# A change to a kernel

A Trainium2 kernel in Tile for eight cores. Each change is traced through the code before it is run; then its result is given, and at the end why.

## The inputs

From the reference program:

~~~python
kernel_name = 'mk_xattn_seq_d1_seqx_r4_e1c75d'
_drawn_inputs = setup_float32
def setup_float32(seed: int=0):
    np.random.seed(seed)
    _w = jnp.asarray
    def _rec_inputs():
        import jax
        import jax.numpy as jnp
        _rk = jax.random.key(0)
        x = -0.0002928 + 1 * jax.random.normal(jax.random.fold_in(_rk, 1), (128, 128, 256), jnp.float32)
        _lenS = 128 - jax.random.randint(jax.random.fold_in(_rk, 7), (128,), 0, max(1, 128 // 4) + 1, jnp.int32)
        _lenS2 = 128 - jax.random.randint(jax.random.fold_in(_rk, 8), (128,), 0, max(1, 128 // 4) + 1, jnp.int32)
        _ctx_1024P = jax.random.normal(jax.random.fold_in(_rk, 11), (128, 16, 256), jnp.float32)
        _ctx_1024c = jax.random.dirichlet(jax.random.fold_in(_rk, 511), 0.3 * jnp.ones((16,), jnp.float32), (128, 128))
        _ctx_1024t = jnp.einsum('bsk,bkd->bsd', _ctx_1024c, _ctx_1024P)
        _ctx_1024t = _ctx_1024t * jax.lax.rsqrt(jnp.mean(jnp.square(_ctx_1024t)) + 1e-12) * 0.953939
        ctx_1024 = -1.39393e-06 + 0.999914 * (_ctx_1024t + 0.3 * jax.random.normal(jax.random.fold_in(_rk, 611), (128, 128, 256), jnp.float32))
        return (x, ctx_1024)
    x, ctx_1024 = _rec_inputs()
    def _L0_xattn_setup():
        import jax, jax.numpy as jnp
        import numpy as np
        B, S, H, N_HEAD = (2, 512, 256, 16)
        NEG = float(-2 ** 32 + 1)
        EPS = 1e-08
        key = jax.random.key(0)
        ks = jax.random.split(key, 11)
        sc = 0.02
        return {'queries': jax.random.normal(ks[0], (B, S, H), dtype=jnp.float32), 'keys': jax.random.normal(ks[1], (B, S, H), dtype=jnp.float32), 'values': jax.random.normal(ks[2], (B, S, H), dtype=jnp.float32), 'Wq': jax.random.normal(ks[3], (H, H), dtype=jnp.float32) * sc, 'bq': jax.random.normal(ks[4], (H,), dtype=jnp.float32) * sc, 'Wk': jax.random.normal(ks[5], (H, H), dtype=jnp.float32) * sc, 'bk': jax.random.normal(ks[6], (H,), dtype=jnp.float32) * sc, 'Wv': jax.random.normal(ks[7], (H, H), dtype=jnp.float32) * sc, 'bv': jax.random.normal(ks[8], (H,), dtype=jnp.float32) * sc, 'Wo': jax.random.normal(ks[9], (H, H), dtype=jnp.float32) * sc, 'bo': jax.random.normal(ks[10], (H,), dtype=jnp.float32) * sc}
    _L0_xattn_all = _L0_xattn_setup()
    _L0_xattn_in = {k: v for k, v in _L0_xattn_all.items() if k in ('Wq', 'bq', 'Wk', 'bk', 'Wv', 'bv', 'Wo', 'bo')}
    del _L0_xattn_all
    return {'x': x, 'ctx_1024': ctx_1024, 'L0_xattn_Wq': _L0_xattn_in['Wq'], 'L0_xattn_bq': _L0_xattn_in['bq'], 'L0_xattn_Wk': _L0_xattn_in['Wk'], 'L0_xattn_bk': _L0_xattn_in['bk'], 'L0_xattn_Wv': _L0_xattn_in['Wv'], 'L0_xattn_bv': _L0_xattn_in['bv'], 'L0_xattn_Wo': _L0_xattn_in['Wo'], 'L0_xattn_bo': _L0_xattn_in['bo']}
def setup_float32(seed=0):
    import zlib
    import numpy as np
    out = dict(_drawn_inputs(seed))
    spreads = {}
    factors = {'ctx_1024': 3.093,
     'L0_xattn_Wq': 8.0,
     'L0_xattn_bq': 8.0,
     'L0_xattn_Wk': 8.0,
     'L0_xattn_bk': 49.5,
     'L0_xattn_Wv': 3.049,
     'L0_xattn_bv': 21.733,
     'L0_xattn_bo': 4.191}
    for name, (base, spread) in spreads.items():
        noise = np.random.default_rng([zlib.crc32(name.encode()), seed]).standard_normal(out[name].shape)
        drawn = base * np.exp(spread * noise) if base else spread * noise
        out[name] = jnp.asarray(drawn.astype(out[name].dtype))
    for name, factor in factors.items():
        out[name] = (out[name] * factor).astype(out[name].dtype)
    return out
def setup_inputs():
    return {k: jnp.asarray(v).astype(jnp.bfloat16) for k, v in setup_float32(0).items()}
~~~

## The kernel

This version passes the check below.

~~~python
import contextlib
from concourse import bass, mybir
from concourse.libnrt import (
    PhysicalAddress,
    get_dma_mask_from_physical,
    logical_to_physical_core_id,
)
from concourse.masks import make_identity
F32 = mybir.dt.float32
BF16 = mybir.dt.bfloat16
U32 = mybir.dt.uint32
ACT = mybir.ActivationFunctionType
ALU = mybir.AluOpType
NB = 16
NF = NB * 256 + NB
C0 = 76.0
NEG = -2.0 ** 32
RLO, RHI = 1e-35, 1e34
KS = 2.0 ** -103
PIECES = [(0, 4), (4, 6)] + [(i, i + 1) for i in range(6, 16)]
def input_shard_spec():
    return {}
def kernel(tc, ins, outs):
    nc = tc.nc
    x, ctx = ins["x"], ins["ctx_1024"]
    out = outs[0]
    with contextlib.ExitStack() as es, contextlib.ExitStack() as fast:
        cst = es.enter_context(tc.sbuf_pool(name="cst", bufs=1))
        big = es.enter_context(tc.sbuf_pool(name="big", bufs=1))
        wk = es.enter_context(tc.sbuf_pool(name="wk", bufs=2))
        wp = es.enter_context(tc.sbuf_pool(name="wp", bufs=8))
        pS = fast.enter_context(tc.psum_pool(name="pS", bufs=2))
        pR = fast.enter_context(tc.psum_pool(name="pR", bufs=2))
        pO = fast.enter_context(tc.psum_pool(name="pO", bufs=2))
        xs = big.tile([128, NB, 256], BF16, name="xs")
        Ta = big.tile([128, 2, 2, NB * 128], BF16, name="Ta")
        res = big.tile([128, NF], BF16, name="res")
        gat = big.tile([128, 7, NF], BF16, name="gat")
        nc.gpsimd.memset(gat[:, :, NB * 256:NF], 0.0)
        nc.gpsimd.memset(res[:, NB * 256:NF], 0.0)
        W = {n: cst.tile([128, 2, 256], BF16, name="w" + n) for n in ("Wk", "Wq", "Wv", "Wo")}
        def loadw(eng, n):
            eng.dma_start(out=W[n][:], in_=ins["L0_xattn_" + n].rearrange("(c p) f -> p c f", p=128))
        bcol = cst.tile([128, 3, 2], BF16, name="bcol")
        def loadb(eng, i, n):
            eng.dma_start(out=bcol[:, i, :], in_=ins["L0_xattn_" + n].rearrange("(c p) -> p c", p=128), allow_slow_non_contiguous=True)
        def loadx(rank, b0, b1):
            src = slice(rank * NB + b0, rank * NB + b1)
            nc.sync.dma_start(out=xs[:, b0:b1, :], in_=x[src].rearrange("b p f -> p b f"))
        def loadt(rank, p0, p1, i):
            src = slice(rank * NB + 2 * p0, rank * NB + 2 * p1)
            nc.sync.dma_start_transpose(out=Ta[:, i, :, p0 * 256:p1 * 256], in_=(ctx, x)[i][src].rearrange("b t f -> (b t) f"))
        bor = cst.tile([1, 256], BF16, name="bor")
        nbv = cst.tile([128, 256], BF16, name="nbv")
        for arm in tc.SwitchCoreId([mybir.EngineType.SP, mybir.EngineType.Activation], n=256):
            rank = arm.logical % 8
            loadb(nc.scalar, 0, "bq")
            loadw(nc.scalar, "Wq")
            loadt(rank, 0, 1, 1)
            loadw(nc.scalar, "Wk")
            loadt(rank, 0, 1, 0)
            loadb(nc.scalar, 1, "bk")
            nc.scalar.preload_act_table_set("natural_log_exp_and_others")
            loadt(rank, 1, 2, 0)
            loadt(rank, 1, 2, 1)
            loadw(nc.sync, "Wv")
            nc.sync.dma_start(out=nbv[:], in_=ins["L0_xattn_bv"][None, :].broadcast_to([128, 256]))
            loadw(nc.sync, "Wo")
            loadb(nc.sync, 2, "bv")
            nc.sync.dma_start(out=bor[:], in_=ins["L0_xattn_bo"][None, :])
            for p0, p1 in ((2, 4), (4, 6), (6, 8)):
                loadt(rank, p0, p1, 0)
                loadt(rank, p0, p1, 1)
                if p0 == 2:
                    loadx(rank, 0, 4)
            for b0 in (4, 8, 12):
                loadx(rank, b0, b0 + 4)
        wo = W["Wo"]
        mbias = cst.tile([128, 1], F32, name="mbias")
        nc.vector.memset(mbias[:], -C0)
        eps = cst.tile([128, 1], F32, name="eps")
        nc.vector.memset(eps[:], 1e-8)
        zero = cst.tile([128, 512], BF16, name="zero")
        nc.vector.memset(zero[:].bitcast(U32), 0)
        ident = cst.tile([128, 128], BF16, name="ident")
        make_identity(nc, ident[:])
        par = cst.tile([128, 2], F32, name="par")
        hm = cst.tile([128, 8, 16], F32, name="hm")
        nc.gpsimd.memset(hm[:], 0.0)
        nc.gpsimd.affine_select(hm[:], hm[:], pattern=[[16, 8], [1, 16]], compare_op=ALU.not_equal, fill=1.0, base=0, channel_multiplier=-1)
        Vx = []
        for i in range(3):
            v = cst.tile([128, 2, 16, 17], BF16, name=f"vx{i}")
            nc.gpsimd.memset(v[:, :, :, 16:17], 1.0)
            Vx.append(v)
        half = cst.tile([128, 4], F32, name="half")
        nc.gpsimd.memset(half[:], 0.5)
        one = cst.tile([128, 1], BF16, name="one")
        nc.gpsimd.memset(one[:], KS)
        fl = cst.tile([128, 16, 17], F32, name="fl")
        off = cst.tile([128, 16, 17], BF16, name="off")
        todo = cst.tile([1, 128], F32, name="todo")
        nbad = cst.tile([1, 1], F32, name="nbad")
        bad = cst.tile([1, 1], mybir.dt.int32, name="bad")
        e1 = cst.tile([128, 1], BF16, name="e1")
        nc.gpsimd.memset(e1[:], 1.0)
        tri = cst.tile([128, 4, 128], BF16, name="tri")
        nc.gpsimd.memset(tri[:], 0.0)
        nc.gpsimd.affine_select(tri[:], tri[:], pattern=[[0, 4], [1, 128]], compare_op=ALU.is_ge, fill=NEG, base=0, channel_multiplier=-1)
        bqf = cst.tile([128, 2], F32, name="bqf")
        bkf = cst.tile([128, 2], F32, name="bkf")
        Rall = cst.tile([128, 16, 17], F32, name="Rall")
        bY = cst.tile([128, 256], BF16, name="bY")
        e2 = cst.tile([128, 128], BF16, name="e2")
        nc.gpsimd.memset(bY[:], 0.0)
        nc.gpsimd.memset(e2[:], 0.0)
        nc.gpsimd.memset(e2[0:1], 1.0)
        nc.gpsimd.memset(e2[32:33], 1.0)
        bf = cst.tile([1, 256], F32, name="bf")
        bh = cst.tile([1, 256], F32, name="bh")
        def biasprep():
            pb = pR.tile([128, 512], F32, name="rot")
            for c in range(2):
                nc.tensor.matmul(pb[0:1, 0:256], lhsT=bcol[:, 2, c:c + 1], rhs=wo[:, c, :], start=c == 0, stop=c == 1)
            nc.vector.tensor_tensor(bf[:], pb[0:1, 0:256], bor[:], op=ALU.add)
        def bias_high():
            nc.vector.tensor_copy(bY[0:1, :], bf[:])
        def bias_rest():
            nc.vector.tensor_tensor(bh[:], bf[:], bY[0:1, :], op=ALU.subtract)
        def bias_low():
            nc.vector.tensor_copy(bY[32:33, :], bh[:])
        KT, QT, Qz, P, S, ps, On, OT, po, rrs, mvs, sds, st6s, yb = ({} for _ in range(14))
        def warm_pe(n):
            for i in range(n):
                w = pO.tile([128, 512], F32, name="po")
                nc.tensor.matmul(w[:, 0:256], lhsT=zero[:, 0:128], rhs=zero[:, 0:256], start=True, stop=True)
        def warm_rot(n):
            w = pR.tile([128, 2, 256], F32, name="rot")
            for i in range(n):
                nc.tensor.matmul(w[:, i % 2, :], lhsT=zero[:, 0:128], rhs=zero[:, 0:256], start=True, stop=True)
        def proj(p, i, w):
            ps[w, p] = a = pR.tile([128, 2, 256], F32, name="rot")
            for oc in range(2):
                oo = slice(oc * 128, (oc + 1) * 128)
                for ic in range(2):
                    nc.tensor.matmul(a[:, oc, :], lhsT=W[w][:, ic, oo], rhs=Ta[:, i, ic, p * 256:(p + 1) * 256], start=ic == 0, stop=ic == 1)
        def k_pe(p):
            proj(p, 0, "Wk")
        def q_pe(p):
            proj(p, 1, "Wq")
        def k_dve(p, oc=0):
            if p not in KT:
                KT[p] = wk.tile([128, 2, 256], BF16, name="KT", bufs=4)
            nc.vector.tensor_scalar(KT[p][:, oc, :], ps["Wk", p][:, oc, :], bkf[:, oc:oc + 1], 0.0, op0=ALU.add, op1=ALU.max)
        def q_relu(p):
            a = ps.pop(("Wq", p))
            QT[p] = wk.tile([128, 2, 256], BF16, name="QT")
            for oc in range(2):
                nc.scalar.activation(QT[p][:, oc, :], a[:, oc, :], ACT.Relu, bias=bqf[:, oc:oc + 1])
        def q_z(p):
            Qz[p] = wk.tile([128, 2, 2, 256], BF16, name="Qz", bufs=4)
            for s in range(2):
                nc.vector.tensor_scalar(Qz[p][:, s], QT[p][:], par[:, s:s + 1], None, op0=ALU.mult)
        def v_pe(p):
            ps["Wv", p] = a = pR.tile([128, 2, 256], F32, name="rot")
            for b in range(2):
                tb = slice((2 * p + b) * 128, (2 * p + b + 1) * 128)
                for ic in range(2):
                    nc.tensor.matmul(a[:, b, :], lhsT=Ta[:, 0, ic, tb], rhs=W["Wv"][:, ic, :], start=ic == 0, stop=ic == 1)
        def v_evac(p):
            a = ps.pop(("Wv", p))
            nb = nbv[:].rearrange("p (h d) -> p h d", d=16)[:, None, :, :].to_broadcast([128, 2, 16, 16])
            nc.vector.tensor_tensor(Vx[p % 3][:, :, :, 0:16], a[:].rearrange("p b (h d) -> p b h d", d=16), nb, op=ALU.max)
        def s_pe(e, mask=False, warm=0):
            B, hf = e // 2, e % 2
            p, tb = B // 2, slice((B % 2) * 128, (B % 2 + 1) * 128)
            S[e] = s_ = pS.tile([128, 2, 2, 2, 128], F32, name="st")
            for i in range(warm):
                nc.tensor.matmul(s_[:, i % 2, 0], lhsT=zero[:, 0:128], rhs=zero[:, 0:256], start=True, stop=True)
            if mask:
                for jj in range(2):
                    nc.tensor.matmul(s_[:, jj], lhsT=ident[:], rhs=tri[:], start=True, stop=False)
            for oc in range(2):
                for jj in range(2):
                    j = hf * 2 + jj
                    pr = slice(32 * j, 32 * j + 32)
                    nc.tensor.matmul(s_[:, jj, oc], lhsT=KT[p][pr, oc, tb], rhs=Qz[p][pr, :, oc, tb], start=not mask, stop=not mask or oc == 1)
        def exp(e, mask=True):
            P[e] = p = wp.tile([128, 2, 2, 2, 128], BF16, name="P")
            nc.scalar.activation(p[:], S.pop(e)[:], ACT.Exp, bias=mbias[:], scale=0.25)
            if mask:
                causal(e)
        def causal(e):
            pm = P[e][:].rearrange("p j o s q -> p (j o s) q")
            nc.gpsimd.affine_select(pm, pm, pattern=[[0, 8], [1, 128]], compare_op=ALU.is_ge, fill=0.0, base=0, channel_multiplier=-1)
        def po_of(B):
            if B not in po:
                po[B] = pO.tile([128, 512], F32, name="po") if B < 15 else pR.tile([128, 512], F32, name="rot")
            return po[B]
        def warm_po(B, n):
            for i in range(n):
                nc.tensor.matmul(po_of(B)[:, 0:256], lhsT=zero[:, 0:128], rhs=zero[:, 0:256], start=True, stop=True)
        def pv_pe(B):
            p, b = B // 2, B % 2
            o = po_of(B)
            for c in range(2):
                nc.tensor.matmul(o[:, 272:273], lhsT=KT[p][:, c, b * 128:(b + 1) * 128], rhs=one[:], start=c == 0, stop=c == 1)
            for hf in range(2):
                for oc in range(2):
                    for jj in range(2):
                        for s in range(2):
                            h = oc * 8 + (hf * 2 + jj) * 2 + s
                            nc.tensor.matmul(o[:, h:h + 257:16], lhsT=P[2 * B + hf][:, jj, oc, s, :], rhs=Vx[p % 3][:, b, h, :], start=True, stop=True)
        def o_recip(B):
            nc.vector.reciprocal(Rall[:, B], po[B][:, 256:273])
        def o_norm(B):
            On[B] = wk.tile([128, 16, 16], BF16, name="On")
            nc.vector.tensor_tensor(On[B][:], po[B][:, 0:256].rearrange("p (d h) -> p h d", h=16),
                                    Rall[:, B, 0:16].rearrange("p (h o) -> p h o", o=1).to_broadcast([128, 16, 16]), op=ALU.mult)
        def o_tr(B):
            pt = po[B][:, 288:416].bitcast(BF16).rearrange("p (c q) -> p c q", c=2)
            ob = On[B][:].rearrange("p h d -> p (h d)")
            for c in range(2):
                nc.tensor.transpose(pt[:, c, :], ob[:, c * 128:(c + 1) * 128], ident[:])
        def o_copy_dve(B):
            OT[B] = wk.tile([128, 2, 128], BF16, name="OT")
            nc.vector.tensor_copy(OT[B][:].bitcast(U32).rearrange("p c q -> p (c q)"), po[B][:, 288:416].bitcast(U32))
        def o_copy(B):
            OT[B] = wk.tile([128, 2, 128], BF16, name="OT")
            nc.scalar.copy(OT[B][:], po[B][:, 288:416].bitcast(BF16).rearrange("p (c q) -> p c q", c=2))
        def y_pe(B):
            nc.tensor.matmul(po[B][:, 0:256], lhsT=e2[:], rhs=bY[:], start=True, stop=False)
            for c in range(2):
                nc.tensor.matmul(po[B][:, 0:256], lhsT=OT[B][:, c, :], rhs=wo[:, c, :], start=False, stop=c == 1)
        def y_bias(B, pool, name, n):
            yb[B] = pool.tile([128, 512], F32, name=name)
            for i in range(n):
                nc.tensor.matmul(yb[B][:, 0:256], lhsT=e2[:], rhs=bY[:], start=True, stop=i < n - 1)
        def y_end(B):
            po[B] = yb.pop(B)
            for c in range(2):
                nc.tensor.matmul(po[B][:, 0:256], lhsT=OT[B][:, c, :], rhs=wo[:, c, :], start=False, stop=c == 1)
        def resid(B):
            rrs[B] = wk.tile([128, 256], BF16, name="rr", bufs=6)
            nc.vector.scalar_tensor_tensor(rrs[B][:], po.pop(B)[:, 0:256], 0.0, xs[:, B, :], op0=ALU.max, op1=ALU.add)
        def stats(B):
            if B % 2 == 0:
                mvs[B // 2] = wk.tile([128, 2, 2], F32, name="mv", bufs=4)
            st6s[B] = wk.tile([128, 6], F32, name="st6")
            nc.vector.bn_stats(st6s[B][:], rrs[B][:])
        def aggr(B):
            nc.vector.bn_aggr(mvs[B // 2][:, B % 2, :], st6s[B][:])
        def pow_(p, b0=0, b1=2):
            if b0 == 0:
                sds[p] = wk.tile([128, 2], F32, name="sd")
            nc.gpsimd.tensor_tensor(sds[p][:, b0:b1], mvs[p][:, b0:b1, 1], half[:, b0:b1], op=ALU.pow)
        def sd_eps(p, b0=0, b1=2):
            sd = sds[p]
            nc.vector.tensor_scalar(sd[:, b0:b1], sd[:, b0:b1], (256.0 / 255.0) ** 0.5, 1e-8, op0=ALU.mult, op1=ALU.add)
        def sd_inv(p, b0=0, b1=2):
            nc.vector.reciprocal(sds[p][:, b0:b1], sds[p][:, b0:b1])
        def sd_ln(B):
            p, b = B // 2, B % 2
            if b == 0:
                sds[p] = wk.tile([128, 2], F32, name="sd")
            nc.scalar.activation(sds[p][:, b:b + 1], mvs[p][:, b, 1:2], ACT.Ln, scale=256.0 / 255.0)
        def sd_exp(B):
            sd = sds[B // 2][:, B % 2:B % 2 + 1]
            nc.scalar.activation(sd, sd, ACT.Exp, scale=0.5)
        def sd_act(B):
            sd_ln(B)
            sd_exp(B)
        def inv_act(B):
            sd = sds[B // 2][:, B % 2:B % 2 + 1]
            nc.scalar.activation(sd, sd, ACT.Ln, bias=eps[:])
            nc.scalar.activation(sd, sd, ACT.Exp, scale=-1.0)
        def off_range(b0, b1):
            nc.gpsimd.tensor_scalar(fl[:, b0:b1], Rall[:, b0:b1], RLO, RHI, op0=ALU.max, op1=ALU.min)
            nc.gpsimd.tensor_tensor(off[:, b0:b1], fl[:, b0:b1], Rall[:, b0:b1], op=ALU.subtract)
        def sd_act_eps(B):
            sd = sds[B // 2][:, B % 2:B % 2 + 1]
            nc.vector.tensor_scalar(sd, sd, 1e-8, None, op0=ALU.add)
        def sd_act_inv(B):
            sd_inv(B // 2, B % 2, B % 2 + 1)
        def norm1(B):
            norm(B // 2, B % 2, B % 2 + 1)
        def norm(p, b0=0, b1=2):
            for b in range(b0, b1):
                nc.vector.tensor_scalar(res[:, (2 * p + b) * 256:(2 * p + b + 1) * 256], rrs[2 * p + b][:], mvs[p][:, b, 0:1], sds[p][:, b:b + 1], op0=ALU.subtract, op1=ALU.mult)
        def piece(end):
            for pi, (b0, b1) in enumerate(PIECES):
                if b1 == end:
                    send(tc, cc, pi, b0, b1, gat, res, out)
        def do(f, i, n, *more):
            if 0 <= i < n:
                f(i, *more)
        ENG = mybir.EngineType
        with tc.manual_schedule(engines={ENG.PE, ENG.Activation, ENG.DVE, ENG.Pool}), contextlib.ExitStack() as coll:
            last = 7
            warm_pe(13)
            nc.vector.tensor_reduce(par[:], hm[:].rearrange("p (m s) i -> p s m i", s=2), axis=mybir.AxisListType.XY, op=ALU.add)
            nc.vector.tensor_copy(bqf[:], bcol[:, 0, :])
            QT[0] = wk.tile([128, 2, 256], BF16, name="QT")
            KT[0] = wk.tile([128, 2, 256], BF16, name="KT", bufs=4)
            Qz[0] = wk.tile([128, 2, 2, 256], BF16, name="Qz", bufs=4)
            for i, w, dst, bias in ((1, "Wq", QT[0], bqf), (0, "Wk", KT[0], bkf)):
                for oc in range(2):
                    a = pR.tile([128, 512], F32, name="rot") if oc == 0 else pO.tile([128, 512], F32, name="po")
                    for ic in range(2):
                        nc.tensor.matmul(a[:, 0:256], lhsT=W[w][:, ic, oc * 128:(oc + 1) * 128], rhs=Ta[:, i, ic, 0:256], start=ic == 0, stop=ic == 1)
                    if i == 1 and oc == 1:
                        nc.vector.tensor_copy(bkf[:], bcol[:, 1, :])
                        nc.vector.tensor_scalar(dst[:, oc, :], a[:, 0:256], bias[:, oc:oc + 1], 0.0, op0=ALU.add, op1=ALU.max)
                    else:
                        nc.scalar.activation(dst[:, oc, :], a[:, 0:256], ACT.Relu, bias=bias[:, oc:oc + 1])
            for oc in range(2):
                for s in range(2):
                    nc.vector.tensor_scalar(Qz[0][:, s, oc], QT[0][:, oc, :], par[:, s:s + 1], None, op0=ALU.mult)
            s_pe(0, warm=3)
            exp(0)
            s_pe(1, warm=3)
            exp(1)
            warm_pe(2)
            k_pe(1)
            k_dve(1)
            k_dve(1, 1)
            q_pe(1)
            q_relu(1)
            nc.vector.tensor_scalar(nbv[:], nbv[:], -1.0, None, op0=ALU.mult)
            s_pe(2)
            exp(2)
            warm_pe(3)
            v_pe(0)
            q_z(1)
            v_evac(0)
            s_pe(3)
            exp(3)
            warm_pe(2)
            s_pe(4)
            exp(4)
            biasprep()
            s_pe(5)
            exp(5)
            v_pe(1)
            bias_high()
            pv_pe(0)
            v_evac(1)
            o_recip(0)
            s_pe(6)
            exp(6)
            o_norm(0)
            k_pe(2)
            k_dve(2)
            k_dve(2, 1)
            q_pe(2)
            q_relu(2)
            o_tr(0)
            bias_rest()
            bias_low()
            s_pe(7)
            o_copy(0)
            exp(7)
            pv_pe(1)
            q_z(2)
            for B in range(2, 13):
                m = B // 2
                odd = B % 2
                if B == 4:
                    cc = coll.enter_context(tc.collective(replica_groups=[list(range(8))], shared_outs=[gat[:]], sems=len(PIECES) + 1))
                e = 2 * B + 2
                do(o_recip, B - 1, 16)
                do(aggr, B - 3, 16)
                if not odd and m >= 2:
                    pow_(m - 2)
                    if m >= 4:
                        off_range(4 * m - 16, min(4 * m - 12, 11))
                do(o_norm, B - 1, 16)
                if odd and m >= 2:
                    norm(m - 2, 1, 2)
                if B > 2:
                    o_copy(B - 2)
                    if not odd:
                        do(q_relu, m + 1, 8)
                    s_pe(e)
                    exp(e)
                    s_pe(e + 1)
                    exp(e + 1)
                if odd and m >= 2:
                    piece(2 * m - 2)
                do(y_pe, B - 2, 16)
                if odd:
                    do(v_pe, m + 1, 8)
                    do(o_tr, B - 1, 16)
                    do(resid, B - 2, 16)
                    do(q_pe, m + 2, 8)
                    if m == 6:
                        warm_rot(4)
                    pv_pe(B)
                    do(stats, B - 2, 16)
                    do(v_evac, m + 1, 8)
                else:
                    do(k_pe, m + 2, 8)
                    if m == 6:
                        warm_rot(4)
                    do(resid, B - 2, 16)
                    do(o_tr, B - 1, 16)
                    if m > 1:
                        do(q_z, m + 1, 8)
                    if m >= 5:
                        warm_rot(4)
                    if m >= 2:
                        sd_eps(m - 2)
                    pv_pe(B)
                    do(stats, B - 2, 16)
                    if m >= 2:
                        sd_inv(m - 2)
                    do(k_dve, m + 2, 8)
                    do(k_dve, m + 2, 8, 1)
                    if m >= 2:
                        norm(m - 2, 0, 1)
                    if m >= 5:
                        piece(2 * m - 3)
            o_recip(12)
            aggr(10)
            o_norm(12)
            norm(4, 1, 2)
            piece(10)
            o_copy(11)
            s_pe(28)
            exp(28)
            s_pe(29)
            sd_act(10)
            exp(29)
            y_pe(11)
            v_pe(7)
            o_tr(12)
            resid(11)
            s_pe(30)
            exp(30, False)
            pv_pe(13)
            stats(11)
            o_copy_dve(12)
            sd_act_eps(10)
            v_evac(7)
            sd_act_inv(10)
            o_recip(13)
            norm1(10)
            piece(11)
            causal(30)
            aggr(11)
            sd_act(11)
            o_norm(13)
            y_pe(12)
            s_pe(31, True)
            exp(31, False)
            resid(12)
            o_tr(13)
            sd_act_eps(11)
            pv_pe(14)
            stats(12)
            o_copy_dve(13)
            sd_act_inv(11)
            aggr(12)
            sd_act(12)
            y_pe(13)
            inv_act(12)
            o_recip(14)
            norm1(11)
            piece(12)
            off_range(11, 15)
            o_norm(14)
            pv_pe(15)
            o_tr(14)
            y_bias(14, pR, "rot", 5)
            o_copy(14)
            resid(13)
            o_recip(15)
            stats(13)
            norm1(12)
            piece(13)
            aggr(13)
            o_norm(15)
            y_end(14)
            sd_ln(13)
            off_range(15, 16)
            o_tr(15)
            y_bias(15, pO, "po", 5)
            sd_exp(13)
            o_copy(15)
            resid(14)
            sd_act_eps(13)
            stats(14)
            sd_act_inv(13)
            aggr(14)
            sd_act(14)
            norm1(13)
            piece(14)
            y_end(15)
            pf = pR.tile([128, 512], F32, name="rot")
            for h in range(17):
                nc.tensor.matmul(pf[0:1, 0:16], lhsT=e1[:], rhs=off[:, :, h], start=h == 0, stop=h == 16)
            resid(15)
            sd_act_eps(14)
            stats(15)
            sd_act_inv(14)
            aggr(15)
            sd_act(15)
            norm1(14)
            piece(15)
            nc.vector.tensor_scalar(res[0:1, NB * 256:NF], pf[0:1, 0:16], 0.0, None, op0=ALU.not_equal)
            sd_act_eps(15)
            sd_act_inv(15)
            norm1(15)
            piece(16)
            nc.vector.tensor_copy(todo[:, 0:NB], res[0:1, NB * 256:NF])
            nc.vector.tensor_copy(todo[:, NB:128].rearrange("p (r b) -> p r b", b=NB), gat[0:1, :, NB * 256:NF])
            nc.vector.tensor_reduce(nbad[:], todo[:], axis=mybir.AxisListType.X, op=ALU.add)
            nc.vector.tensor_copy(bad[:], nbad[:])
        fast.close()
        n = nc.values_load(bad[:], min_val=0, max_val=128)
        with tc.If(n != 0):
            exact(tc, ins, out, W, ident, hm, bcol, nbv, bor, todo, n)
def send(tc, cc, pi, b0, b1, gat, res, out):
    nc = tc.nc
    total = 3 * 16 + 4 * 8
    ov = out.rearrange("(r b) p f -> r p b f", b=NB)
    sl = slice(b0 * 256, NF if b1 == NB else b1 * 256)
    for arm in tc.SwitchCoreId([mybir.EngineType.Pool, mybir.EngineType.SP], n=256):
        rank = arm.logical % 8
        if rank == 0:
            nc.sync.dma_start(out=ov[0][:, b0:b1, :], in_=res[:, b0 * 256:b1 * 256].rearrange("p (b f) -> p b f", f=256))
            if pi == 0:
                cc.wait_entry_barrier(synchronizes=[gat[:, :, sl]])
            cc.wait_inc(cc.sems[pi], total, acquire=[gat[:, :, sl]])
            for b in range(b0, b1):
                nc.sync.dma_start(out=ov[1:8, :, b, :].rearrange("r p f -> p r f"), in_=gat[:, :, b * 256:b * 256 + 256])
        else:
            node = arm.node_id_4
            dst = logical_to_physical_core_id(arm.logical - rank, node & 1, trn_type="TRN2")
            src = int(arm) % 128
            pa = PhysicalAddress.from_phys(dst)
            mask = get_dma_mask_from_physical(src, dst)
            cc.remote_dma(gat[:, rank - 1, sl], res[:, sl], remote_sem=cc.sems[pi], local_sem=cc.sems[len(PIECES)],
                          pid=pa.pnc, routing_id=pa.rid, dma_engine_mask=mask)
            if pi == len(PIECES) - 1:
                cc.wait_inc(cc.sems[len(PIECES)], len(PIECES) * bin(mask).count("1"), acquire_for_writing=[res[:]], block_collective=True)
def exact(tc, ins, out, W, ident, hm, bcol, nbv, bor, todo, n):
    nc = tc.nc
    with (tc.sbuf_pool(name="fs", bufs=1) as fs, tc.psum_pool(name="fp", bufs=1) as fp):
        def sb(shape, dt, name):
            return fs.tile(shape, dt, name="f_" + name)
        def psum(shape, dt, name):
            return fp.tile(shape, dt, name="f_" + name)
        h8 = sb([128, 8], F32, "h8")
        nc.vector.tensor_reduce(h8[:], hm[:], axis=mybir.AxisListType.X, op=ALU.add)
        bf = sb([128, 2, 2], F32, "bf")
        nc.vector.tensor_copy(bf[:], bcol[:, 0:2, :])
        one = sb([128, 128], BF16, "one")
        nc.vector.memset(one[:], 1.0)
        half = sb([128, 1], F32, "half")
        nc.vector.memset(half[:], 0.5)
        num = sb([1, 128], F32, "num")
        nc.gpsimd.iota(num[:], pattern=[[1, 128]], base=1, channel_multiplier=0, allow_small_or_imprecise_dtypes=True)
        with tc.For_i(0, n, 1):
            pick = sb([1, 128], F32, "pick")
            top = sb([1, 1], F32, "top")
            idx = sb([1, 1], mybir.dt.int32, "idx")
            nc.vector.tensor_tensor(pick[:], todo[:], num[:], op=ALU.mult)
            nc.vector.tensor_reduce(top[:], pick[:], axis=mybir.AxisListType.X, op=ALU.max)
            nc.vector.tensor_scalar(idx[:], top[:], -1.0, None, op0=ALU.add)
            nc.vector.tensor_scalar(pick[:], num[:], top[:, 0:1], None, op0=ALU.not_equal)
            nc.vector.tensor_tensor(todo[:], todo[:], pick[:], op=ALU.mult)
            i = nc.values_load(idx[:], min_val=0, max_val=127)
            cx = sb([128, 2, 256], BF16, "cx")
            nc.sync.dma_start(out=cx[:, 0, :], in_=ins["ctx_1024"][bass.ds(i, 1)].rearrange("b p f -> p (b f)"))
            nc.sync.dma_start(out=cx[:, 1, :], in_=ins["x"][bass.ds(i, 1)].rearrange("b p f -> p (b f)"))
            pt = psum([128, 2, 2, 128], BF16, "pt")
            for a in range(2):
                for c in range(2):
                    nc.tensor.transpose(pt[:, a, c, :], cx[:, a, c * 128:(c + 1) * 128], ident[:])
            T = sb([128, 2, 2, 128], BF16, "T")
            nc.vector.tensor_copy(T[:], pt[:])
            KQ = sb([128, 2, 2, 128], BF16, "KQ")
            pq = psum([128, 2, 2, 128], F32, "pq")
            for a, w in enumerate(("Wk", "Wq")):
                for oc in range(2):
                    for ic in range(2):
                        nc.tensor.matmul(pq[:, a, oc, :], lhsT=W[w][:, ic, oc * 128:(oc + 1) * 128], rhs=T[:, a, ic, :], start=ic == 0, stop=ic == 1)
            for a in range(2):
                for oc in range(2):
                    nc.vector.tensor_scalar(KQ[:, a, oc, :], pq[:, a, oc, :], bf[:, 1 - a, oc:oc + 1], 0.0, op0=ALU.add, op1=ALU.max)
            pv = psum([128, 256], F32, "pv")
            for ic in range(2):
                nc.tensor.matmul(pv[:], lhsT=T[:, 0, ic, :], rhs=W["Wv"][:, ic, :], start=ic == 0, stop=ic == 1)
            vf = sb([128, 256], F32, "vf")
            V = sb([128, 256], BF16, "V")
            nc.vector.tensor_tensor(vf[:], pv[:], nbv[:], op=ALU.subtract)
            nc.vector.tensor_scalar(V[:], vf[:], 0.0, None, op0=ALU.max)
            pk = psum([128, 128], F32, "pk")
            for c in range(2):
                nc.tensor.matmul(pk[:], lhsT=one[:], rhs=KQ[:, 0, c, :], start=c == 0, stop=c == 1)
            keep = sb([128, 128], F32, "keep")
            drop = sb([128, 128], F32, "drop")
            nc.vector.tensor_scalar(keep[:], pk[:], 0.0, None, op0=ALU.not_equal)
            nc.vector.tensor_scalar(drop[:], keep[:], -1.0, -NEG, op0=ALU.add, op1=ALU.mult)
            On = sb([128, 256], BF16, "On")
            for h in range(16):
                oc, m = h // 8, h % 8
                Qm = sb([128, 128], BF16, "Qm")
                nc.vector.tensor_scalar(Qm[:], KQ[:, 1, oc, :], h8[:, m:m + 1], None, op0=ALU.mult)
                psc = psum([128, 128], F32, "psc")
                nc.tensor.matmul(psc[:], lhsT=Qm[:], rhs=KQ[:, 0, oc, :], start=True, stop=True)
                t = sb([128, 128], F32, "t")
                nc.vector.scalar_tensor_tensor(t[:], psc[:], 0.25, keep[:], op0=ALU.mult, op1=ALU.mult)
                nc.vector.tensor_tensor(t[:], t[:], drop[:], op=ALU.add)
                nc.gpsimd.affine_select(t[:], t[:], pattern=[[-1, 128]], compare_op=ALU.is_ge, fill=NEG, base=0, channel_multiplier=1)
                mx = sb([128, 2], F32, "mx")
                nc.vector.tensor_reduce(mx[:, 0:1], t[:], axis=mybir.AxisListType.X, op=ALU.max)
                nc.vector.tensor_scalar(t[:], t[:], mx[:, 0:1], None, op0=ALU.subtract)
                p = sb([128, 128], BF16, "p")
                nc.scalar.activation(p[:], t[:], ACT.Exp)
                ppt = psum([128, 128], BF16, "ppt")
                nc.tensor.transpose(ppt[:], p[:], ident[:])
                pT = sb([128, 128], BF16, "pT")
                nc.vector.tensor_copy(pT[:], ppt[:])
                nc.vector.tensor_reduce(mx[:, 0:1], p[:], axis=mybir.AxisListType.X, op=ALU.add)
                nc.vector.reciprocal(mx[:, 1:2], mx[:, 0:1])
                po = psum([128, 16], F32, "po")
                nc.tensor.matmul(po[:], lhsT=pT[:], rhs=V[:, h * 16:h * 16 + 16], start=True, stop=True)
                nc.vector.tensor_scalar(On[:, h * 16:h * 16 + 16], po[:], mx[:, 1:2], None, op0=ALU.mult)
            pot = psum([128, 2, 128], BF16, "pt")
            for c in range(2):
                nc.tensor.transpose(pot[:, c, :], On[:, c * 128:(c + 1) * 128], ident[:])
            OT = sb([128, 2, 128], BF16, "OT")
            nc.vector.tensor_copy(OT[:], pot[:])
            py = psum([128, 256], F32, "pv")
            nc.tensor.matmul(py[:], lhsT=one[0:1, :], rhs=bor[:, 0:256], start=True, stop=False)
            for c in range(2):
                nc.tensor.matmul(py[:], lhsT=OT[:, c, :], rhs=W["Wo"][:, c, :], start=False, stop=c == 1)
            rr = sb([128, 256], F32, "rr")
            nc.vector.scalar_tensor_tensor(rr[:], py[:], 0.0, cx[:, 1, :], op0=ALU.max, op1=ALU.add)
            st6 = sb([128, 6], F32, "st6")
            mv = sb([128, 2], F32, "mv")
            nc.vector.bn_stats(st6[:], rr[:])
            nc.vector.bn_aggr(mv[:], st6[:])
            sd = sb([128, 1], F32, "sd")
            nc.gpsimd.tensor_tensor(sd[:], mv[:, 1:2], half[:], op=ALU.pow)
            nc.vector.tensor_scalar(sd[:], sd[:], (256.0 / 255.0) ** 0.5, 1e-8, op0=ALU.mult, op1=ALU.add)
            nc.vector.reciprocal(sd[:], sd[:])
            y = sb([128, 256], BF16, "y")
            nc.vector.tensor_scalar(y[:], rr[:], mv[:, 0:1], sd[:], op0=ALU.subtract, op1=ALU.mult)
            nc.sync.dma_start(out=out[bass.ds(i, 1)].rearrange("b p f -> p (b f)"), in_=y[:])
~~~

## The check

Each version is built for the chip and then run in the instruction-level simulator with its race detector on. The run must end, and the outputs must be finite and agree with the reference within bounds. A version can fail by a data race, a semaphore race, a deadlock, NaN or inf, wrong values, a read of memory that it has not written, or a refusal by the build. The simulator fills memory that was never written with NaN and refuses most reads of bytes that still belong to an earlier tile. Tile gives a tile its slot at its first write; tiles of one tag take their slots in the order in which the code first writes them, while other ready work may be reordered; a deadlock over slots is found when the kernel is built.

## Change 1, to the kernel above

~~~diff
--- before.py
+++ after.py
@@ -93,6 +93,7 @@
             v = cst.tile([128, 2, 16, 17], BF16, name=f"vx{i}")
             nc.gpsimd.memset(v[:, :, :, 16:17], 1.0)
             Vx.append(v)
+        Vs = [cst.tile([128, 2, 8, 17], BF16, name=f"vs{i}") for i in range(3)]
         half = cst.tile([128, 4], F32, name="half")
         nc.gpsimd.memset(half[:], 0.5)
         one = cst.tile([128, 1], BF16, name="one")
@@ -104,9 +105,14 @@
         bad = cst.tile([1, 1], mybir.dt.int32, name="bad")
         e1 = cst.tile([128, 1], BF16, name="e1")
         nc.gpsimd.memset(e1[:], 1.0)
-        tri = cst.tile([128, 4, 128], BF16, name="tri")
+        tri = cst.tile([128, 2, 192], BF16, name="tri")
         nc.gpsimd.memset(tri[:], 0.0)
-        nc.gpsimd.affine_select(tri[:], tri[:], pattern=[[0, 4], [1, 128]], compare_op=ALU.is_ge, fill=NEG, base=0, channel_multiplier=-1)
+        def keep_causal(t, n, fill):
+            hi = t[64:128].rearrange("p n (t q) -> p (n t) q", q=64)
+            nc.gpsimd.affine_select(hi, hi, pattern=[[0, 3 * n], [1, 64]], compare_op=ALU.is_ge, fill=fill, base=0, channel_multiplier=-1)
+            lo = t[0:64, :, 0:64]
+            nc.gpsimd.affine_select(lo, lo, pattern=[[0, n], [1, 64]], compare_op=ALU.is_ge, fill=fill, base=0, channel_multiplier=-1)
+        keep_causal(tri[:], 2, NEG)
         bqf = cst.tile([128, 2], F32, name="bqf")
         bkf = cst.tile([128, 2], F32, name="bkf")
         Rall = cst.tile([128, 16, 17], F32, name="Rall")
@@ -171,28 +177,33 @@
             a = ps.pop(("Wv", p))
             nb = nbv[:].rearrange("p (h d) -> p h d", d=16)[:, None, :, :].to_broadcast([128, 2, 16, 16])
             nc.vector.tensor_tensor(Vx[p % 3][:, :, :, 0:16], a[:].rearrange("p b (h d) -> p b h d", d=16), nb, op=ALU.max)
+            nc.vector.tensor_copy(Vs[p % 3][64:128], Vx[p % 3][0:64].rearrange("p b (g s) d -> p b g s d", s=2)[:, :, :, 1])
         def s_pe(e, mask=False, warm=0):
             B, hf = e // 2, e % 2
             p, tb = B // 2, slice((B % 2) * 128, (B % 2 + 1) * 128)
-            S[e] = s_ = pS.tile([128, 2, 2, 2, 128], F32, name="st")
+            S[e] = s_ = pS.tile([128, 2, 512], F32, name="st")
             for i in range(warm):
-                nc.tensor.matmul(s_[:, i % 2, 0], lhsT=zero[:, 0:128], rhs=zero[:, 0:256], start=True, stop=True)
+                nc.tensor.matmul(s_[:, i % 2, 0:256], lhsT=zero[:, 0:128], rhs=zero[:, 0:256], start=True, stop=True)
             if mask:
                 for jj in range(2):
-                    nc.tensor.matmul(s_[:, jj], lhsT=ident[:], rhs=tri[:], start=True, stop=False)
+                    nc.tensor.matmul(s_[:, jj, 0:384], lhsT=ident[:], rhs=tri[:], start=True, stop=False)
             for oc in range(2):
                 for jj in range(2):
                     j = hf * 2 + jj
                     pr = slice(32 * j, 32 * j + 32)
-                    nc.tensor.matmul(s_[:, jj, oc], lhsT=KT[p][pr, oc, tb], rhs=Qz[p][pr, :, oc, tb], start=not mask, stop=not mask or oc == 1)
+                    o = s_[:, jj, oc * 192:oc * 192 + 192]
+                    lo, hi = slice(tb.start, tb.start + 64), slice(tb.start + 64, tb.stop)
+                    flags = dict(start=not mask, stop=not mask or oc == 1)
+                    nc.tensor.matmul(o[:, 64:192], lhsT=KT[p][pr, oc, tb], rhs=Qz[p][pr, :, oc, hi], **flags)
+                    for s in range(2):
+                        nc.tensor.matmul(o[64 * s:64 * s + 64, 0:64], lhsT=KT[p][pr, oc, lo], rhs=Qz[p][pr, s, oc, lo], **flags)
         def exp(e, mask=True):
-            P[e] = p = wp.tile([128, 2, 2, 2, 128], BF16, name="P")
-            nc.scalar.activation(p[:], S.pop(e)[:], ACT.Exp, bias=mbias[:], scale=0.25)
+            P[e] = p = wp.tile([128, 2, 384], BF16, name="P")
+            nc.scalar.activation(p[:], S.pop(e)[:, :, 0:384], ACT.Exp, bias=mbias[:], scale=0.25)
             if mask:
                 causal(e)
         def causal(e):
-            pm = P[e][:].rearrange("p j o s q -> p (j o s) q")
-            nc.gpsimd.affine_select(pm, pm, pattern=[[0, 8], [1, 128]], compare_op=ALU.is_ge, fill=0.0, base=0, channel_multiplier=-1)
+            keep_causal(P[e][:].rearrange("p j (o t) -> p (j o) t", o=2), 4, 0.0)
         def po_of(B):
             if B not in po:
                 po[B] = pO.tile([128, 512], F32, name="po") if B < 15 else pR.tile([128, 512], F32, name="rot")
@@ -210,7 +221,11 @@
                     for jj in range(2):
                         for s in range(2):
                             h = oc * 8 + (hf * 2 + jj) * 2 + s
-                            nc.tensor.matmul(o[:, h:h + 257:16], lhsT=P[2 * B + hf][:, jj, oc, s, :], rhs=Vx[p % 3][:, b, h, :], start=True, stop=True)
+                            pj = P[2 * B + hf][:, jj, oc * 192:oc * 192 + 192]
+                            nc.tensor.matmul(o[64:128, h:h + 257:16], lhsT=pj[:, 64 + 64 * s:128 + 64 * s], rhs=Vx[p % 3][:, b, h, :], start=True, stop=True)
+                            k = slice(64 * s, 64 * s + 64)
+                            v = Vs[p % 3][k, b, h // 2, :] if s else Vx[p % 3][k, b, h, :]
+                            nc.tensor.matmul(o[0:64, h:h + 257:16], lhsT=pj[k, 0:64], rhs=v, start=True, stop=True)
         def o_recip(B):
             nc.vector.reciprocal(Rall[:, B], po[B][:, 256:273])
         def o_norm(B):
~~~

### Trace

1. The hunks, in the diff's order.
 - `Vs`: three new `[128, 2, 8, 17]` BF16 tiles in `cst`.
 - `tri` becomes `[128, 2, 192]`. `keep_causal` masks partitions 64:128 and 0:64 with two Pool instructions.
 - `v_evac` gains a VectorE copy from `Vx` partitions 0:64 into `Vs` partitions 64:128.
 - `s_pe` keeps a two-bank tile, now `[128, 2, 512]`, of which 384 columns per bank are used. Each score block becomes one matmul for queries 64:128 and two for queries 0:64.
 - `exp` and `causal`: `P` is now `[128, 2, 384]`.
 - `pv_pe`: each head becomes two matmuls, one into `o[64:128]` and one into `o[0:64]`.

2. Space. `Vs` adds 3 × 2·8·17·2 = 1632 bytes per partition. `P` shrinks from 2048 to 1536 bytes in eight slots, and `tri` from 1024 to 768. `st` stays at 4096 bytes, which is two banks. Space closes.

3. Layout of one score block, `o = s_[:, jj, oc*192:oc*192+192]`. For B=0, `tb`=0:128, `lo`=0:64 and `hi`=64:128.
 - Columns 64:128 hold s=0 and 128:192 hold s=1, with queries 64..127 against all 128 keys.
 - Columns 0:64 hold queries 0..63 against keys 0..63, with s=0 on partitions 0:64 and s=1 on partitions 64:128.
 - The rhs `Qz[p][pr, :, oc, hi]` has 2·64 = 128 elements against 128 output columns.
 - With oc=1 the block is columns 192:384, so `S[:, :, 0:384]` is written in full before `exp` reads it. For B=31//2=15, `tb`=128:256 and `lo`=128:192, which stays in bounds.
 No unwritten read arises here.

4. Do the `start` flags destroy a neighbour? Unmasked, every score matmul is its own group. The Trainium skill's PSUM page says that `first_mm` clears bits, not data, so finished columns survive. For e=31 the `tri` matmul writes columns 0:384 of each bank with `start=True`, and all later ones have `start=False`. Each column receives one mask and one score. On the `start` flags this closes.

5. The masks. For `hi`, local partition r is key r in block 0 (s=1, low) and key 64+r in blocks 1 and 2, whose queries are 64+q. The condition q−r ≥ 0 is right in all three. For `lo`, key r and query q satisfy the same condition. Keys 0..63 against queries 64..127 are never masked, correctly. The merge `(n t)` is uniform: 192 = 3·64, and for `P` the strides 384 and 192 merge into four groups and then twelve.
 The formula needs the channel number to count from the operand's first partition. The Trainium skill does not say, so a smaller doubt remains.

6. The new copy. `(g s)` with s=2 and index 1 selects odd heads, giving `[64, 2, 8, 17]` and matching `Vs[64:128]`. The ones in column 16 come along, written earlier by the Pool memset. In `pv_pe`, h = oc·8+(hf·2+jj)·2+s, so s=1 is odd and `h // 2` is g. Is `Vs[0:64]` ever read? No: `k`=64:128 whenever s=1. Does VectorE accept the move to other partitions? `bias_low` already copies `bf`-side partition 0 into `bY[32:33]`. The copy follows the evacuation that it reads, and Tile tracks both tiles. With p%3 rotation, `v_evac(3)` overwrites `Vs[0]` only after the tracked reads by `pv_pe(0)` and `pv_pe(1)`.

7. Row tiles in `s_pe`. Row tile j = hf·2+jj goes to bank jj. Within one instance every score write into a bank comes from the same 32 rows, for oc=0 and oc=1 alike. The column halves use disjoint partitions. No cross-row pair shares a bank here.

8. Row tiles in `pv_pe`. `po` is `[128, 512]` F32, one bank. For hf=0, oc=0, jj=0:
 - s=0: `o[64:128, 0:257:16]`, K=128; then `o[0:64, 0:257:16]` with `pj[0:64, 0:64]`, K=64 on array rows 0:64.
 - s=1: `o[64:128, 1:258:16]`, K=128; then `o[0:64, 1:258:16]` with `pj[64:128, 0:64]` and `Vs[64:128]`, K=64 on array rows 64:128.
 Both low writes hit the same bank and quadrants 0 and 1, from different row tiles of the same 64×64 shape. In a middle trip (h=8, 9) and the last (h=14, 15) the same pair recurs, eight pairs for each B.

9. Does something order rows 0:64 before rows 64:128 there? No wait comes from Tile between these two TensorE instructions: it gives TensorE writes in one tensor queue order only, and excepts row tiles from being safe that way. The Trainium skill's PSUM page says that different row tiles cannot access one bank at the same time and that software must synchronise them. It reports the collision on one bank × quadrant even though the columns differ.

10. Does the K=128 matmul between them separate the two? It occupies array columns 64:128, while both low matmuls occupy columns 0:64, so the subarrays are disjoint from either neighbour. It writes quadrants 2 and 3, so in quadrants 0 and 1 consecutive writers are still the two row tiles. On the other side, it has another tiling shape and spans all rows, and the measured collision was between tiles of one mode. If a change of shape empties the array, the pair never overlaps. The Trainium skill does not say that it does; it gives in-order start and completion, which still allows overlap.

11. Remaining operands. lhsT and rhs start together at partition 0 or 64, and the outputs start at 0 or 64. The stepped output `h:h+257:16` has 17 columns, equal to the rhs count, ending at 15+256=271. Column 272 keeps its finished key sum. `o_recip` reads 256:273 with all 128 partitions written. Arithmetic, shapes and slots hold.

12. Weighing. The values are right on paper, provided the mask's channel number is local. The foremost fault is step 8's pair: two row tiles writing one bank and the same quadrants with no wait, met first in `pv_pe(0)`. The uncertainty is whether the full-row matmul between them counts as a separator. The forecast is a PSUM bank conflict, with a pass close behind.

Verdict before the run: it fails with a data race (chance of passing: 43 in 100).

### Result

The version failed with a data race.

~~~text
concourse.bass_interp.WorkerRaceCondition: Worker process crashed during simulation: 1 (exit code 1), 2 (exit code 1), 3 (exit code 1), 4 (exit code 1), 5 (exit code 1), 6 (exit code 1), 7 (exit code 1), 8 (exit code 1)
Worker 1 raised bass_rust.PsumBankConflict: PSUM bank conflict (core 0): PE WRITE(po_6542) and the earlier PE WRITE(po_6542) both use PSUM bank 6, partitions 0-31, and nothing orders them: the earlier instruction is PE instruction #256 and engine PE is only synchronized with PE instructions through #186. PSUM collision: two Tensor Engine matmuls from different row tiles (stationary operands at SBUF partitions 0 and 64, tiling mode 64x64) write the same PSUM bank quadrant (partitions 0-63 and 0-63) without ordering. The PE array runs different row tiles of one tiling mode concurrently; on trn2  [cut]
Prior Instruction I-6546 :  PE Matmult out=[dt.float32@po_6542_set:[[512, 64], [16, 17]]] in=[dt.bfloat16@vx0_6290_set:[[544, 64], [1, 17]], dt.bfloat16@P_6399_set:[[768, 64], [1, 64]]] start_tensor_calc=True stop_tensor_calc=True tile_size=(64, 64) tile_position=(0, 0) ldweights=False  layer=timed_kernel
Current Instruction I-6548 :  PE Matmult wait:S[DVE_88]>=18 out=[dt.float32@po_6542_set+1:[[512, 64], [16, 17]]] in=[dt.bfloat16@vs0_6296_set+17408:[[272, 64], [1, 17]], dt.bfloat16@P_6399_set+49152:[[768, 64], [1, 64]]] start_tensor_calc=True stop_tensor_calc=True tile_size=(64, 64) tile_position=(64, 0) ldweights=False  layer=timed_kernel
Prior Instruction Traceback:
File "kernel.py", line 361, in kernel
pv_pe(0)
File "kernel.py", line 228, in pv_pe
nc.tensor.matmul(o[0:64, h:h + 257:16], lhsT=pj[k, 0:64], rhs=v, start=True, stop=True)
~~~

## Why change 1 failed

Another version passed the same check. Against the failing version (the hunks that bear on the fault; one other is left out):

~~~diff
--- before.py
+++ after.py
@@ -93,7 +93,11 @@
             v = cst.tile([128, 2, 16, 17], BF16, name=f"vx{i}")
             nc.gpsimd.memset(v[:, :, :, 16:17], 1.0)
             Vx.append(v)
-        Vs = [cst.tile([128, 2, 8, 17], BF16, name=f"vs{i}") for i in range(3)]
+        Vs = []
+        for i in range(3):
+            v = cst.tile([128, 2, 8, 2, 17], BF16, name=f"vs{i}")
+            nc.gpsimd.memset(v[:], 0.0)
+            Vs.append(v)
         half = cst.tile([128, 4], F32, name="half")
         nc.gpsimd.memset(half[:], 0.5)
         one = cst.tile([128, 1], BF16, name="one")
@@ -177,7 +181,8 @@
             a = ps.pop(("Wv", p))
             nb = nbv[:].rearrange("p (h d) -> p h d", d=16)[:, None, :, :].to_broadcast([128, 2, 16, 16])
             nc.vector.tensor_tensor(Vx[p % 3][:, :, :, 0:16], a[:].rearrange("p b (h d) -> p b h d", d=16), nb, op=ALU.max)
-            nc.vector.tensor_copy(Vs[p % 3][64:128], Vx[p % 3][0:64].rearrange("p b (g s) d -> p b g s d", s=2)[:, :, :, 1])
+            for s in range(2):
+                nc.vector.tensor_copy(Vs[p % 3][64 * s:64 * s + 64, :, :, s], Vx[p % 3][0:64].rearrange("p b (g s) d -> p b g s d", s=2)[:, :, :, s])
         def s_pe(e, mask=False, warm=0):
             B, hf = e // 2, e % 2
             p, tb = B // 2, slice((B % 2) * 128, (B % 2 + 1) * 128)
@@ -219,13 +223,11 @@
             for hf in range(2):
                 for oc in range(2):
                     for jj in range(2):
+                        h = oc * 8 + (hf * 2 + jj) * 2
+                        pj = P[2 * B + hf][:, jj, oc * 192:oc * 192 + 192]
                         for s in range(2):
-                            h = oc * 8 + (hf * 2 + jj) * 2 + s
-                            pj = P[2 * B + hf][:, jj, oc * 192:oc * 192 + 192]
-                            nc.tensor.matmul(o[64:128, h:h + 257:16], lhsT=pj[:, 64 + 64 * s:128 + 64 * s], rhs=Vx[p % 3][:, b, h, :], start=True, stop=True)
-                            k = slice(64 * s, 64 * s + 64)
-                            v = Vs[p % 3][k, b, h // 2, :] if s else Vx[p % 3][k, b, h, :]
-                            nc.tensor.matmul(o[0:64, h:h + 257:16], lhsT=pj[k, 0:64], rhs=v, start=True, stop=True)
+                            nc.tensor.matmul(o[64:128, h + s:h + s + 257:16], lhsT=pj[:, 64 + 64 * s:128 + 64 * s], rhs=Vx[p % 3][:, b, h + s, :], start=True, stop=True)
+                        nc.tensor.matmul(o[0:64, 0:272].rearrange("p (d h) -> p h d", h=16)[:, h:h + 2, :], lhsT=pj[:, 0:64], rhs=Vs[p % 3][:, b, h // 2], start=True, stop=True)
         def o_recip(B):
             nc.vector.reciprocal(Rall[:, B], po[B][:, 256:273])
         def o_norm(B):
~~~

The message reports a PSUM bank conflict between two TensorE writes in `pv_pe(0)`.

For h=0, `nc.tensor.matmul(o[0:64, h:h + 257:16], lhsT=pj[k, 0:64], ...)` contracts over partitions 0:64 (I-6546, `tile_position=(0, 0)`). For h=1 the same line uses `k`=64:128 and `Vs` (I-6548, `tile_position=(64, 0)`, output at `po_6542_set+1`). Both write bank 6, partitions 0-63, in mode 64x64.

The deciding rule is in the message and the Trainium skill's PSUM page: row tiles of one tiling mode run concurrently and may not write one bank × quadrant unordered. The prior write is PE instruction #256, but PE is synchronized only through #186. I-6548's wait is on `DVE_88`, and with it PE is still synchronized only through #186, so I-6546 is not covered. The K=128 matmul between the two did not count as an order.

The repair writes both heads with one matmul, `lhsT=pj[:, 0:64]`, K=128. `Vs` is memset to zero and filled only at `[64 * s:64 * s + 64, :, :, s]`, so each head's cross terms vanish. No 64-row tile is left in `pv_pe`, which is a cure.

That page measured error 1004 for such writes at ≥4 fp32 columns; these have 17. Whether the full-row matmul between them keeps a chip safe is not run.

The trace in hindsight. Steps 8 and 9 decided it: they named the h=0 and h=1 low writes, rows 0:64 and 64:128, one bank and quadrants, with no wait, first in `pv_pe(0)`. The message prints that same pair.

Recounted: 1632 bytes for `Vs`, 1536 for a `P` slot, 17 columns, last column 271, eight pairs for each B.

Step 10 was left open; the checker does not accept the K=128 matmul as a separator, while the chip stays open.

Step 5's doubt, whether the mask's channel number counts from the operand's first partition, is met in the simulator as far as the printed hunks show: none of them changes `keep_causal`, and that version's values passed. Step 6 leaned on `bias_low` for the partition move; the passing version still copies `Vx[0:64]` into `Vs[64:128]`.

To carry over. When a matmul is split so that its operands start at different SBUF partitions, compare every pair of row tiles of one tiling mode that writes the same PSUM bank and quadrant, even at different columns, and look for a real wait or an explicit drain: a matmul of another shape between them did not count as one here.
